# A change to a kernel

A Trainium2 kernel in raw Bass for eight cores. Each change is traced through the code before it is run; then its result is given, and at the end why.

## The inputs

From the reference program:

~~~python
kernel_name = 'mk_adaln_ffn_d4_seqx_r8_904e47'
~~~

The reference program's inputs, by name, type and shape, before any split over the cores:

~~~text
x: float32 [128, 32, 512]
cond_128: float32 [128, 128]
fside_S_0: float32 [32]
L0_cond_W0: float32 [128, 128]
L0_cond_b0: float32 [128]
L0_cond_W1: float32 [128, 128]
L0_cond_b1: float32 [128]
L0_cond_W2: float32 [128, 8]
L0_cond_b2: float32 [8]
L0_cond_weight: float32 [8, 32, 32, 1]
L0_cond_bias_k: float32 [8, 32]
L0_ffn_W: float32 [512, 512]
L0_ffn_bias: float32 [512]
L0_ffn_A: float32 [16, 16, 512]
L0_ffn_Bf: float32 [16, 512, 16]
L0_ffn_coeffs: float32 [16]
L0_ffn_scales: float32 [16]
L1_cond_weight: float32 [32, 8, 9]
L1_cond_c_weight: float32 [32, 128]
L1_ffn_router_w: float32 [4, 512]
L1_ffn_A: float32 [4, 16, 512]
L1_ffn_B: float32 [4, 512, 16]
L2_cond_W0: float32 [128, 128]
L2_cond_b0: float32 [128]
L2_cond_W1: float32 [128, 128]
L2_cond_b1: float32 [128]
L2_cond_W2: float32 [128, 8]
L2_cond_b2: float32 [8]
L2_cond_weight: float32 [8, 32, 32, 1]
L2_cond_bias_k: float32 [8, 32]
L2_ffn_weight: float32 [512, 512]
L2_ffn_bias: float32 [512]
L2_ffn_lora_A: float32 [3, 16, 512]
L2_ffn_lora_B: float32 [3, 512, 16]
L2_ffn_lora_start_indices: int32 [4]
L3_cond_weight: float32 [32, 8, 9]
L3_cond_c_weight: float32 [32, 128]
L3_ffn_inter_w: float32 [512, 2048]
L3_ffn_inter_b: float32 [2048]
L3_ffn_output_w: float32 [2048, 512]
L3_ffn_output_b: float32 [512]
~~~

## The kernel

This version passes the check below. Parts that the changes do not touch are left out, as marked.

~~~python
from contextlib import ExitStack
import numpy as np
import concourse.bass as bass
from concourse import mybir
F32 = mybir.dt.float32
F32R = mybir.dt.float32r
I32 = mybir.dt.int32
ALU = mybir.AluOpType
ACT = mybir.ActivationFunctionType
AXX = mybir.AxisListType.X
CORES = 8
P = 128
B_ALL, C, D = 128, 32, 512
B = B_ALL // CORES
ROWS = B * C
NB = P // C
T = B // NB
S = D // P
HALVES = 2
HR = ROWS // HALVES
HT = T // HALVES
HB = B // HALVES
G = 4
CG = C // G
KW = 9
PAD = KW // 2
SHIFTS = 3
MK = 8
COND = 128
E0, R = 16, 16
ER = E0 * R // P
# ... lines 32 to 34 left out
R2 = E2 * R
FF = 2048
FK = FF // P
GROUPS = 4
FG = FK // GROUPS
LORA1_SCALE = 4.0
PIECE = S * D
W0, W2 = 0, 1
PIECES = 2 + 2 * GROUPS
RAW_SLOTS, SPLIT_SLOTS, HID_SLOTS = 2, 4, 3
def up_piece(g):
    return 2 + 2 * g
def down_piece(g):
    return 3 + 2 * g
def columns(*fields):
    at, n = {}, 0
    for name, width in fields:
        at[name] = slice(n, n + width)
        n += width
    return at, n
FIRST, FIRST_W = columns(
# ... lines 56 to 59 left out
FIRST_PARTS = {"first": slice(0, FIRST["cw1"].start), "third": slice(FIRST["cw1"].start, FIRST_W)}
MIXP, MIXP_W = columns(("mask", NB), ("bk0", MK), ("bk2", MK), ("wk0", C * MK), ("ident", P), ("adapter", 1),
                       ("wk2", C * MK), ("lower", E1 * E1))
MIXP_PARTS = {"mix_a": slice(0, MIXP["wk2"].start), "mix_b": slice(MIXP["wk2"].start, MIXP_W)}
MERGE, MERGE_W = columns(("Bf0", D), ("A0", D), ("Bf1", D), ("A1", D))
MERGE_PARTS = {"merge0": slice(0, MERGE["A0"].stop), "merge1": slice(MERGE["Bf1"].start, MERGE_W)}
LATER, LATER_W = columns(("bias0", S), ("bias2", S), ("outb", S), ("interb", FK), ("A1", S * NF1), ("A2", S * R2))
LORA, LORA_W = columns(("B1", D), ("B2", D))
BANDS_W = 2 * SHIFTS * P
WIDE2 = D + R2
WARM = 10
SUM_W = 16
IDS, IDS_W = columns(("starts", 4), ("batch", B))
class Links:
    def __init__(self, eng, sem):
        self.eng, self.sem, self.n = eng, sem, 0
    def __call__(self, instruction):
        self.n += 1
        instruction.then_inc(self.sem, 1)
        self.eng.wait_ge(self.sem, self.n)
def program(nc, a, out):
    with ExitStack() as ctx:
        def sb(name, shape, dt=F32):
            return ctx.enter_context(nc.sbuf_tensor(name, shape, dt))
        def sem(name):
            return ctx.enter_context(nc.semaphore(name))
        def hi_lo(name, shape):
            return {part: sb(f"{name}_{part}", shape, F32R) for part in ("hi", "lo")}
        psum = ctx.enter_context(nc.psum_tensor("psum", [P, 8, 512], F32))
        first = sb("first_pack", [P, FIRST_W])
        mixp = sb("mix_pack", [P, MIXP_W])
        later = sb("later_pack", [P, LATER_W])
# ... lines 92 to 99 left out
        ones_r = sb("ones", [P, P], F32R)
        ones = ones_r[:].bitcast(F32)
# ... lines 102 to 117 left out
        rows_all = sb("rows", [P, T * WIDE2])
        rows = rows_all[:, 0:T * D].rearrange("p (t d) -> p t d", t=T)
# ... lines 120 to 137 left out
        w_sum, a2_sum = sb("chunks_summed", [P, D]), sb("a2_summed", [P, R2])
        sums = sb("weight_sums", [P, S + 1])
# ... lines 140 to 150 left out
        out_stored = sem("out_stored")
        h_done, ctx_done, att_done, merged = sem("h_done"), sem("ctx_done"), sem("att_done"), sem("merged")
        att_placed, conv_turned = sem("att_placed"), sem("conv_turned")
        spread_done, z0_done, mixed0 = sem("spread_done"), sem("z0_done"), sem("mixed0")
        turned, convolved = sem("turned"), sem("convolved")
        feat_done, sums_done, gated_turned = sem("feat_done"), sem("sums_done"), sem("gated_turned")
        delta, z_done, mid_mixed = sem("delta"), sem("z_done"), sem("mid_mixed")
        mixed2, up_done, down_done, summed = sem("mixed2"), sem("up_done"), sem("down_done"), sem("out_summed")
        h_gelu, att_exp, spread_kept = sem("h_gelu"), sem("att_exp"), sem("spread_kept")
        agg2_ready, prod2_ready, bias_added = sem("agg2_ready"), sem("prod2_ready"), sem("bias_added")
        w2_summed, a2_summed = sem("w2_summed"), sem("a2_summed")
        w0_hi, x_hi, win_hi = sem("w0_hi"), sem("x_hi"), sem("win_hi")
        gate_exp, gatedT_hi, sums_kept = sem("gate_exp"), sem("gatedT_hi"), sem("sums_kept")
        x2_hi, z_kept, midT_hi = sem("x2_hi"), sem("z_kept"), sem("midT_hi")
        conv_kept, feat_kept, conv3_hi = sem("conv_kept"), sem("feat_kept"), sem("conv3_hi")
        gelu, hid_hi = sem("gelu"), sem("hid_hi")
        piece_hi, small_hi = sem("piece_hi"), sem("small_hi")
# ... lines 168 to 174 left out
        midT_masked, midT_lo, x3_done = sem("midT_masked"), sem("midT_lo"), sem("x3_done")
        conv3_lo, hid_lo, out_done, chain = sem("conv3_lo"), sem("hid_lo"), sem("out_done"), sem("vector_chain")
        filled, w0_lo = sem("filled"), sem("w0_lo")
        small_split, pool_chain = sem("small_split"), sem("gpsimd_chain")
# ... lines 179 to 185 left out
        small_loras = lora[:], {k: v[:] for k, v in low2.items()}
        small_a2 = (later[:, LATER["A2"]].rearrange("p (s f) -> p s f", s=S), {k: v[:, :, D:] for k, v in w2.items()})
        BANDS, A2S, LORAS = 1, 2, 3
        def bank_pair(h):
            return psum[:, 4 + 2 * h:6 + 2 * h, :].rearrange("p k (s r) -> p (k s) r", s=S // 2)
        def win_ps(q):
            return psum[:, (q + 2) % T, :].rearrange("p (b m) -> p b m", b=NB)
        def conv_ps(q):
            return psum[:, 4 + q, :].rearrange("p (b m) -> p b m", b=NB)
        def feat_ps(h):
            return psum[:, 2, 0:HT * NF1].rearrange("p (t f) -> p t f", t=HT)
        def back_ps(q):
            return psum[:, (q + 2) % T, :].rearrange("p (b j o) -> p b j o", b=NB, j=S)
        def gatedT_ps(h):
            return psum[0:E1 * R, (3, 6)[h], 0:HR]
        def up_ps(f):
            return psum[:, (f + 2) % 4, :]
        def z_ps(t):
            return psum[:, 2 * (t % 2):2 * (t % 2) + 2, 0:WIDE2 // 2]
        def midT_ps(h):
            return psum[0:R2, (7, 0)[h], 0:HR]
        def res_half(h):
            return res[:, h * HB:(h + 1) * HB].rearrange("p b s c -> p s b c")
        def input_part(v, k, h):
            return v[:].rearrange("p (s b c) -> p s b c", s=S, c=C)[:, 2 * k:2 * k + 2, h * HB:(h + 1) * HB]
        def by_batch(v):
            return v.rearrange("p (b c) -> p b c", c=C)
        def piece_part(part, n, q):
            return w2[part][:, q, 0:D] if n == W2 else piece[part][n % SPLIT_SLOTS][:, q]
        def half(h):
            return slice(h * HR, (h + 1) * HR)
        def tile(q):
            return slice(q * P, (q + 1) * P)
        def quad(q):
            return slice(q * NB, (q + 1) * NB)
        def bias_diagonal(eng, part):
            return eng.tensor_tensor(
                diag[2][part].rearrange("p (t f) -> p t f", t=T), ident.unsqueeze(1).to_broadcast([P, T, P]),
                aggb_part[part][:, :, 1:2].bitcast(F32).to_broadcast([P, T, P]), ALU.mult)
        def mixing_products(eng, s, layer):
            return eng.tensor_tensor(
                prod, mixp[:, MIXP[f"wk{layer}"]].rearrange("p (o k) -> p o k", o=C).unsqueeze(1)
                .to_broadcast([P, T, C, MK]), att[:, :, s, :].unsqueeze(2).to_broadcast([P, T, C, MK]), ALU.mult)
        def mixing_matrix(eng, layer):
            eng.tensor_tensor(
                mix[layer][:].rearrange("p t (r o) -> p t r o", o=C),
                agg[:].unsqueeze(2).to_broadcast([P, T, NB, C]),
                mixp[:, MIXP["mask"]].unsqueeze(1).unsqueeze(3).to_broadcast([P, T, NB, C]), ALU.mult)\
                .then_inc(mix_ready, 1)
        block = ctx.enter_context(nc.Block())
        @block.sync
        def _(sp):
            def load(name, dst):
                sp.dma_start(dst, a[name]).then_inc(loaded[name], 16)
            def load_piece(n):
                sp.dma_start(raw[:, n % RAW_SLOTS].rearrange("p s f -> p (s f)"), a["pieces"][n])\
                    .then_inc(piece_loaded[n % RAW_SLOTS], 16)
            def load_first(part):
                sp.dma_start(first[:, FIRST_PARTS[part]], a["first"][:, FIRST_PARTS[part]])\
                    .then_inc(loaded[part], 16)
            def load_merge(name):
                part = MERGE_PARTS[name]
                sp.dma_start(merge[:, part], a["merge"][:, part]).then_inc(loaded[name], 16)
            def load_x(h):
                x = a["xT"][:, h * S * HR:(h + 1) * S * HR]
                sp.dma_start(res[:, h * HB:(h + 1) * HB].rearrange("p b s c -> p (b s c)"), x)\
                    .then_inc(loaded[f"x{h}"], 16)
            def load_mix(name):
                part = MIXP_PARTS[name]
                sp.dma_start(mixp[:, part], a["mixp"][:, part]).then_inc(loaded[name], 16)
            def load_w0(n):
                sp.dma_start(raw[:, W0, 2 * n:2 * n + 2].rearrange("p s f -> p (s f)"),
                             a["pieces"][W0][:, 2 * n * D:2 * (n + 1) * D]).then_inc(w0_loaded[n], 16)
            load_first("first")
            load_merge("merge0")
            load_merge("merge1")
            load_mix("mix_a")
            load("xr", rows_all[:, 0:T * D])
            for n in range(2):
                load_w0(n)
            for h in range(HALVES):
                load_x(h)
            load("bands", bands[:])
            load_first("third")
            load("later", later[:])
            load_mix("mix_b")
            load_piece(W2)
            load("lora", lora[:])
            sp.wait_ge(w0_lo, S)
            load_piece(up_piece(0))
            sp.wait_ge(piece_split, W2)
            sp.wait_ge(w2_summed, 1)
            load_piece(down_piece(0))
            for n in range(4, PIECES):
                sp.wait_ge(piece_split, n - 2)
                load_piece(n)
            for s in range(S - 1):
                sp.wait_ge(out_done, s + 1)
                sp.dma_start(out[:, s], rows[:, s]).then_inc(out_stored, 16)
            for h in range(HALVES):
                sp.wait_ge(out_done, S + h)
                sp.dma_start(out[:, S - 1, half(h)], rows[:, S - 1, half(h)]).then_inc(out_stored, 16)
            sp.wait_ge(out_stored, 16 * (S + 1))
        @block.gpsimd
        def _(pool):
            link = Links(pool, pool_chain)
            nc.gpsimd.memset(ones, 1.0).then_inc(filled, 1)
            for part in ("hi", "lo"):
                for end in (0, P + 1):
                    nc.gpsimd.memset(win[part][:, :, end:end + 1].bitcast(F32), 0.0).then_inc(filled, 1)
            nc.gpsimd.memset(midS[:].bitcast(F32), 0.0).then_inc(filled, 1)
            nc_sum = nc.gpsimd.tensor_tensor
            def small_low(n, src, parts):
                pool.wait_ge(small_hi, n)
                nc.gpsimd.tensor_tensor(parts["lo"], src, parts["hi"].bitcast(F32), ALU.subtract)\
                    .then_inc(small_split, 1)
            def piece_low(n):
                for q in range(S):
                    pool.wait_ge(piece_hi, S * (n - 1) + q + 1)
                    part = {k: piece_part(k, n, q) for k in piece}
                    last = nc.gpsimd.tensor_tensor(part["lo"], raw[:, n % RAW_SLOTS, q], part["hi"].bitcast(F32),
                                                   ALU.subtract)
                last.then_inc(piece_split, 1)
            pool.wait_ge(mix_ready, 1)
            pool.wait_ge(w0_lo, S)
            small_low(BANDS, *small_bands)
            pool.wait_ge(loaded["mix_b"], 16)
            mixing_products(nc.gpsimd, 1, 2).then_inc(prod2_ready, 1)
            piece_low(W2)
            small_low(A2S, *small_a2)
            piece_low(up_piece(0))
            small_low(LORAS, *small_loras)
            pool.wait_ge(agg2_ready, 1)
            mixing_matrix(nc.gpsimd, 2)
            pool.wait_ge(bias_split, 1)
            bias_diagonal(nc.gpsimd, "hi").then_inc(diag_hi, 1)
            bias_diagonal(nc.gpsimd, "lo").then_inc(diag_lo, 1)
            a2 = later[:, LATER["A2"]].rearrange("p (s f) -> p s f", s=S)
            link(nc_sum(a2_sum[:], a2[:, 0], a2[:, 1], ALU.add))
            link(nc_sum(a2_sum[:], a2_sum[:], a2[:, 2], ALU.add))
            nc_sum(a2_sum[:], a2_sum[:], a2[:, 3], ALU.add).then_inc(a2_summed, 1)
            pool.wait_ge(x2_lo, 2 * HALVES)
            for n in range(down_piece(0), PIECES):
                piece_low(n)
        @block.tensor
        def _(pe):
            def product(dst, lhsT, rhs, start=True, stop=True):
                return nc.tensor.matmul(dst, lhsT, rhs, start=start, stop=stop)
            TERMS = (("hi", "hi"), ("lo", "hi"), ("hi", "lo"))
            def turned_in(v, h):
                return {k: x[:].rearrange("p (s r) -> p s r", s=S)[:, :, half(h)] for k, x in v.items()}
            def hidden_layer(n, src):
                for s, layer in enumerate((0, 2)):
                    last = product(psum[:, n, s * B:(s + 1) * B], first[:, FIRST[f"W{n}_{layer}"]], src(s))
                last.then_inc(h_done, 1)
            def do_attention():
                pe.wait_ge(h_gelu, 2)
                for s, layer in enumerate((0, 2)):
                    last = product(psum[0:B, 2, s * MK:(s + 1) * MK], h1[:, s, :], first[:, FIRST[f"W2_{layer}"]])
                last.then_inc(att_done, 1)
            def keep_warm(n):
                for _ in range(n):
                    product(psum[:, 7, 0:P], ones, ones)
            def merge_rank(e, chunks):
                pe.wait_ge(bf_scaled, e + 1)
                for q in chunks:
                    last = product(psum[:, 4 + q, :], rank_in[e][:, tile(q)], rank_out[e], e == 0, e == ER - 1)
                    if e == ER - 1:
                        last.then_inc(merged, 1)
            def spread_bias(layer, bank, alone):
                pe.wait_ge(diag_hi, layer // 2 + 1)
                product(psum[:, bank, :], ones_r[:], diag[layer]["hi"], True, False)
                pe.wait_ge(diag_lo, layer // 2 + 1)
                return product(psum[:, bank, :], ones_r[:], diag[layer]["lo"], False, alone)
            def do_sums(bank):
                pe.wait_ge(w2_summed, 1)
                pe.wait_ge(a2_summed, 1)
                for s in range(S + 1):
                    w = w_sum[:, s * P:(s + 1) * P] if s < S else a2_sum[:]
                    last = product(psum[0:w.shape[1], bank, s * SUM_W:(s + 1) * SUM_W], w, ones[:, 0:SUM_W])
                last.then_inc(sums_done, 1)
            pe.wait_ge(filled, 1)
            keep_warm(WARM)
            pe.wait_ge(loaded["first"], 16)
            hidden_layer(0, lambda s: condT)
            keep_warm(2)
            pe.wait_ge(h_gelu, 1)
            hidden_layer(1, lambda s: h0[:, s, :])
            keep_warm(2)
            do_attention()
            keep_warm(4)
            pe.wait_ge(loaded["merge0"], 16)
            merge_rank(0, range(3))
            pe.wait_ge(att_ready, 1)
            product(psum[:, 3, 0:T * 2 * MK], first[0:B, FIRST["place"]],
                    att_tiles[:].rearrange("p t n k -> p (t n k)")).then_inc(att_placed, 1)
            merge_rank(0, range(3, S))
            pe.wait_ge(loaded["merge1"], 16)
            merge_rank(1, range(S))
            def do_mix0(s):
                for t in range(T):
                    last = product(psum[:, s, tile(t)], rows[:, t, tile(s)], mix[0][:, t, :], False, t == T - 1)
                last.then_inc(mixed0, 1)
            def do_z0(h, k, n):
                i, j = TERMS[n]
                pe.wait_ge(w0_lo if i == "lo" else w0_hi, k + 1)
                pe.wait_ge(x_lo if j == "lo" else x_hi, k + 1)
                for s in range(S):
                    if k == 0 and n == 0 and s % 2 == 0:
                        pe.wait_ge(w0_added, 2 * h + s // 2 + 1)
                    last = product(bank_pair(h)[:, s, :], piece[i][W0][:, k, tile(s)],
                                   act2[j][:, k * ROWS + h * HR:k * ROWS + (h + 1) * HR],
                                   k == 0 and n == 0 and s % 2 == 0, k == S - 1 and n == 2 and s % 2 == 1)
                    if k == S - 1 and n == 2 and s % 2:
                        last.then_inc(z0_done, 1)
            def do_turn(h, ready):
                pe.wait_ge(ready, S * (h + 1))
                for b in range(h * HB, (h + 1) * HB):
                    last = nc.tensor.transpose(win_ps(b // NB)[:, b % NB, :], res[:, b].rearrange("p s c -> p (s c)"),
                                               ident)
                    if b % NB == NB - 1:
                        last.then_inc(turned, 1)
            def do_conv(layer, q, terms=(0, 1, 2)):
                for n in terms:
                    i, j = TERMS[n]
                    pe.wait_ge(win_lo if j == "lo" else win_hi, T * layer + q + 1)
                    for d in range(SHIFTS):
                        last = product(conv_ps(q), band[i][:, layer, d, :], win[j][:, quad(q), d:d + P],
                                       n == 0 and d == 0, n == 2 and d == SHIFTS - 1)
                if 2 in terms:
                    last.then_inc(convolved, 1)
            def do_back(layer, q):
                pe.wait_ge(conv_based, T * layer + q + 1)
                for b in range(NB):
                    last = nc.tensor.transpose(back_ps(q)[:, b].rearrange("p j o -> p (j o)"),
                                               conv_pre[:, q % 2, b], ident)
                last.then_inc(conv_turned, 1)
# ... lines 423 to 434 left out
            for s in range(2):
                last = product(psum[:, 0, s * B:(s + 1) * B], first[:, FIRST[("cw1", "cw3")[s]]], condT)
            last.then_inc(ctx_done, 1)
            for k in range(S):
                for n in range(3):
                    do_z0(1, k, n)
            do_turn(0, x1_done)
            pe.wait_ge(small_split, BANDS)
            pe.wait_ge(filled, 5)
            do_conv(0, 0, (0, 1))
            pe.wait_ge(ctx_kept, 1)
            do_turn(1, x1_done)
            do_conv(0, 0, (2,))
            do_conv(0, 1)
            do_back(0, 0)
            do_conv(0, 2, (0,))
            do_back(0, 1)
            do_conv(0, 2, (1,))
            def do_feat(h):
                pe.wait_ge(conv_kept, HT * (h + 1))
                for t in range(HT):
                    for j in range(S):
                        last = product(feat_ps(h)[:, t, :], conv[:, j, tile(HT * h + t)],
                                       later[:, LATER["A1"]].rearrange("p (s f) -> p s f", s=S)[:, j, :],
                                       j == 0, j == S - 1)
                last.then_inc(feat_done, 1)
            def do_gated_turn(h):
                pe.wait_ge(gated_done, h + 1)
                for t in range(HT * h, HT * (h + 1)):
                    last = nc.tensor.transpose(gatedT_ps(h)[:, t % HT * P:(t % HT + 1) * P],
                                               gated[:, t].rearrange("p e r -> p (e r)"), ident)
                last.then_inc(gated_turned, 1)
            def do_delta(h):
                pe.wait_ge(gatedT_lo, h + 1)
                for s in range(S):
                    for part in ("hi", "lo"):
                        last = product(bank_pair(h)[:, s, :], low2[part][:, s * P:(s + 1) * P], gatedT[:, half(h)],
                                       part == "hi", part == "lo")
                    if s % 2:
                        last.then_inc(delta, 1)
            pe.wait_ge(loaded["later"], 16)
            do_feat(0)
            do_conv(0, 2, (2,))
            do_conv(0, 3)
            do_back(0, 2)
            do_gated_turn(0)
            do_back(0, 3)
            pe.wait_ge(small_split, LORAS)
            do_delta(0)
            do_feat(1)
            def do_z(t, parts=(0, 1)):
                x = turned_in(act2, t // HT)
                if t >= 2:
                    pe.wait_ge(z_kept, t - 1)
                for p in parts:
                    n = 0
                    for terms in (TERMS[:2], TERMS[2:]):
                        for k in range(S):
                            for i, j in terms:
                                pe.wait_ge(x2_lo if j == "lo" else x2_hi, 2 * (t // HT) + k // 2 + 1)
                                last = product(z_ps(t)[:, p, :], x[j][:, k, t % HT * P:(t % HT + 1) * P],
                                               w2[i][:, k, p * (WIDE2 // 2):(p + 1) * (WIDE2 // 2)],
                                               n == 0, n == 3 * S - 1)
                                n += 1
                if 1 in parts:
                    last.then_inc(z_done, 1)
            def do_mid_mix(h):
                pe.wait_ge(z_kept, HT * (h + 1))
                for t in range(HT):
                    last = product(midT_ps(h)[:, t * P:(t + 1) * P], z[:, HT * h + t, D:], mix[2][:, HT * h + t, :])
                last.then_inc(mid_mixed, 1)
            def do_mix2(h, chunks):
                for s in chunks:
                    for t in range(HT):
                        product(bank_pair(h)[:, s, t * P:(t + 1) * P], z[:, HT * h + t, s * P:(s + 1) * P],
                                mix[2][:, HT * h + t, :], s % 2 == 0 and t == 0, False)
            def do_adapters(h):
                pe.wait_ge(midT_lo, h + 1)
                for s in range(S):
                    for part in ("hi", "lo"):
                        last = product(bank_pair(h)[:, s, :], low2[part][:, D + s * P:D + (s + 1) * P],
                                       midS[:, half(h)], False, s % 2 == 1 and part == "lo")
                    if s % 2:
                        last.then_inc(mixed2, 1)
            pe.wait_ge(small_split, A2S)
            pe.wait_ge(piece_split, W2)
            do_z(0)
            do_gated_turn(1)
            pe.wait_ge(feat_kept, HALVES)
            do_z(1, (0,))
            do_delta(1)
            do_z(1, (1,))
            do_z(2)
            pe.wait_ge(x2_done, 2 * S)
            spread_bias(2, 6, True).then_inc(spread_done, 1)
            do_sums(4)
            pe.wait_ge(mix_ready, 2)
            do_mid_mix(0)
            do_z(3)
            pe.wait_ge(sums_kept, 1)
            do_mix2(0, range(S - 1))
            do_mid_mix(1)
            do_mix2(0, range(S - 1, S))
            do_adapters(0)
            pe.wait_ge(bias_added, HALVES)
            pe.wait_ge(spread_kept, 1)
            do_mix2(1, range(S))
            do_turn(0, x3_done)
            do_adapters(1)
            do_conv(1, 0)
            do_turn(1, x3_done)
            do_conv(1, 1)
            do_back(1, 0)
            do_conv(1, 2)
            do_back(1, 1)
            do_conv(1, 3)
            do_back(1, 2)
            def do_up(f, b0, b1):
                n = 0
                g = up_piece(f // FG)
                w = {k: x[g % SPLIT_SLOTS][:, :, f % FG * P:(f % FG + 1) * P] for k, x in piece.items()}
                v = {k: x[:].rearrange("p (j r) -> p j r", j=S)[:, :, b0 * C:b1 * C] for k, x in act2.items()}
                for i, k in TERMS:
                    if f < 2:
                        pe.wait_ge(conv3_lo if k == "lo" else conv3_hi, b1 // NB)
                    for j in range(S):
                        last = product(up_ps(f)[:, b0 * C:b1 * C], w[i][:, j, :], v[k][:, j], n == 0, n == 3 * S - 1)
                        n += 1
                return last
            def do_down(f, s):
                g = down_piece(f // FG)
                w = {k: x[g % SPLIT_SLOTS][:, f % FG, s * P:(s + 1) * P] for k, x in piece.items()}
                for n, (i, j) in enumerate(TERMS):
                    last = product(psum[:, 4 + s, :], w[i], hid[j][:, f % HID_SLOTS, :], f == 0 and n == 0,
                                   f == FK - 1 and n == 2)
                return last
# ... lines 571 to 577 left out
            for f in range(FK - 2):
# ... lines 579 to 583 left out
                if f % FG == 0:
                    pe.wait_ge(piece_split, down_piece(f // FG))
                pe.wait_ge(hid_lo, f + 1)
                for s in range(S):
# ... lines 588 to 594 left out
        def _(act):
            act.dma_start(ids[:], a["ids"]).then_inc(loaded["ids"], 16)
            act.wait_ge(filled, 1)
            nc.scalar.activation(scratch[:, 0:1], ones[:, 0:1], ACT.Gelu)
            def gelu_layer(n):
                act.wait_ge(loaded["first"], 16)
                act.wait_ge(h_done, n + 1)
                for s, layer in enumerate((0, 2)):
                    last = nc.scalar.activation((h0, h1)[n][:, s, :], psum[:, n, s * B:(s + 1) * B], ACT.Gelu,
                                                bias=first[:, FIRST[f"b{n}_{layer}"]])
                last.then_inc(h_gelu, 1)
            def w0_high(q):
                act.wait_ge(w0_added, q + 1)
                nc.scalar.copy(piece["hi"][W0][:, q], raw[:, W0, q]).then_inc(w0_hi, 1)
            def x_high(s):
                act.wait_ge(mixed0, s + 1)
                nc.scalar.copy(act2["hi"][:, s * ROWS:(s + 1) * ROWS], psum[:, s, :]).then_inc(x_hi, 1)
            gelu_layer(0)
            gelu_layer(1)
            nc.scalar.activation(scratch[:, 0:1], ones[:, 0:1], ACT.Exp)
            act.wait_ge(att_shifted, 1)
            nc.scalar.activation(att16[:], att16[:], ACT.Exp).then_inc(att_exp, 1)
            def keep_spread2(bank):
                act.wait_ge(spread_done, 1)
                nc.scalar.copy(spread2[:], psum[0:R2, bank, :]).then_inc(spread_kept, 1)
            def keep_sums(bank):
                act.wait_ge(sums_done, 1)
                nc.scalar.copy(sums[:, 0:S], psum[:, bank, 0:S * SUM_W].rearrange("p (s f) -> p s f", s=S)[:, :, 0])
                nc.scalar.copy(sums[0:R2, S:S + 1], psum[0:R2, bank, S * SUM_W:S * SUM_W + 1])\
                    .then_inc(sums_kept, 1)
            def small_high(name, src, parts):
                act.wait_ge(loaded[name], 16)
                nc.scalar.copy(parts["hi"], src).then_inc(small_hi, 1)
            act.wait_ge(bias_split, 1)
            for part, ready in (("hi", diag_hi), ("lo", diag_lo)):
                for t in range(T):
                    last = nc.scalar.activation(diag[0][part][:, t * P:(t + 1) * P], ident, ACT.Copy,
                                                scale=aggb_part[part][:, t, 0:1].bitcast(F32))
                last.then_inc(ready, 1)
            w0_high(0)
            x_high(0)
            w0_high(1)
# ... lines 637 to 641 left out
            def keep_win(layer, q):
                act.wait_ge(turned, T * layer + q + 1)
                nc.scalar.copy(win["hi"][:, quad(q), 1:P + 1], win_ps(q)).then_inc(win_hi, 1)
            def piece_high(n, chunks=range(S)):
                act.wait_ge(piece_loaded[n % RAW_SLOTS], 16 * ((n + 1) // RAW_SLOTS))
                if n == W0 + SPLIT_SLOTS:
                    act.wait_ge(z0_done, 2 * HALVES)
                elif n == W2 + SPLIT_SLOTS:
                    act.wait_ge(z_done, T)
                elif n > W2 + SPLIT_SLOTS:
                    act.wait_ge(down_done if n % 2 else up_done, FG * ((n - SPLIT_SLOTS - 2) // 2 + 1))
                for q in chunks:
                    nc.scalar.copy(piece_part("hi", n, q), raw[:, n % RAW_SLOTS, q]).then_inc(piece_hi, 1)
            def keep_conv(q):
                act.wait_ge(conv_turned, q + 1)
                nc.scalar.copy(conv[:, :, tile(q)].rearrange("p j (b o) -> p b j o", o=C), back_ps(q))\
                    .then_inc(conv_kept, 1)
            small_high("bands", *small_bands)
            piece_high(W2)
            small_high("later", *small_a2)
            piece_high(up_piece(0))
            for q in range(T):
                keep_win(0, q)
            small_high("lora", *small_loras)
            piece_high(down_piece(0), range(0, 1))
            keep_conv(0)
            piece_high(down_piece(0), range(1, 2))
            keep_conv(1)
            piece_high(down_piece(0), range(2, S))
            def exp_gates(h):
                act.wait_ge(gate_shifted, h + 1)
                nc.scalar.activation(gate[:, HT * h:HT * (h + 1)], gate[:, HT * h:HT * (h + 1)], ACT.Exp)\
                    .then_inc(gate_exp, 1)
            def keep_gated(h):
                act.wait_ge(gated_turned, h + 1)
                nc.scalar.copy(gatedT[0:E1 * R, half(h)], gatedT_ps(h)).then_inc(gatedT_hi, 1)
            def split_x2(h):
                for k in range(2):
                    act.wait_ge(x2_done, S * h + 2 * (k + 1))
                    nc.scalar.copy(input_part(act2["hi"], k, h), res_half(h)[:, 2 * k:2 * k + 2]).then_inc(x2_hi, 1)
            def keep_feat(h):
                act.wait_ge(feat_done, h + 1)
                nc.scalar.copy(feat[:, HT * h:HT * (h + 1), :], feat_ps(h)).then_inc(feat_kept, 1)
            keep_feat(0)
            exp_gates(0)
            keep_conv(2)
            keep_gated(0)
            keep_conv(3)
            split_x2(0)
            keep_feat(1)
            exp_gates(1)
            def keep_z(t):
                act.wait_ge(z_done, t + 1)
                nc.scalar.copy(z[:, t, :].rearrange("p (i f) -> p i f", i=2), z_ps(t)).then_inc(z_kept, 1)
            def split_midT(h):
                act.wait_ge(midT_masked, h + 1)
                nc.scalar.copy(midS[0:R2, half(h)], midT[:, half(h)]).then_inc(midT_hi, 1)
            act.wait_ge(filled, 6)
            keep_gated(1)
            nc.scalar.activation(table_load[:], ones[:, 0:1], ACT.Gelu_apprx_tanh)
            keep_z(0)
            split_x2(1)
            keep_z(1)
            keep_z(2)
            keep_spread2(6)
            keep_sums(4)
            split_midT(0)
            keep_z(3)
            split_midT(1)
            for q in range(T):
                keep_win(1, q)
            def conv3_high(q):
                act.wait_ge(conv_turned, T + q + 1)
                nc.scalar.copy(act2["hi"][:].rearrange("p (j r) -> p j r", j=S)[:, :, tile(q)]
                               .rearrange("p j (b o) -> p b j o", o=C), back_ps(q)).then_inc(conv3_hi, 1)
            for q in range(T):
                conv3_high(q)
            piece_high(up_piece(1))
            piece_high(down_piece(1))
            later_pieces = {FG: up_piece(2), FG + 2: down_piece(2), 2 * FG: up_piece(3), 2 * FG + 2: down_piece(3)}
            for f in range(FK):
                act.wait_ge(up_done, f + 1)
                if f >= 2:
                    act.wait_ge(hid_lo, f - 1)
                nc.scalar.activation(hidden[:, f % 2], up_ps(f), ACT.Gelu_apprx_tanh,
                                     bias=later[:, LATER["interb"]][:, f:f + 1]).then_inc(gelu, 1)
                act.wait_ge(gelu, f + 1)
                if f >= HID_SLOTS:
                    act.wait_ge(down_done, f - HID_SLOTS + 1)
                nc.scalar.copy(hid["hi"][:, f % HID_SLOTS], hidden[:, f % 2]).then_inc(hid_hi, 1)
                if f in later_pieces:
                    piece_high(later_pieces[f])
        @block.vector
        def _(dve):
            link = Links(dve, chain)
            dve.wait_ge(loaded["ids"], 16)
            link(nc.vector.tensor_copy(idf[:], ids[:]))
            batch = idf[:, IDS["batch"]]
            for n in range(4):
                start = idf[:, IDS["starts"]][:, n:n + 1]
                link(nc.vector.tensor_scalar(count[:], batch, start, None, ALU.is_ge) if n == 0 else
                     nc.vector.scalar_tensor_tensor(out=count[:], in0=batch, scalar=start, in1=count[:],
                                                    op0=ALU.is_ge, op1=ALU.add))
            dve.wait_ge(loaded["first"], 16)
            link(nc.vector.tensor_tensor(scale, scale, first[:, FIRST["scal"]], ALU.mult))
            def scale_rank(e):
                dve.wait_ge(loaded[f"merge{e}"], 16)
                nc.vector.tensor_scalar(rank_out[e], rank_out[e], scale[:, e:e + 1], None, ALU.mult)\
                    .then_inc(bf_scaled, 1)
            def mixed_biases():
                link(nc.vector.tensor_tensor(
                    bk_prod[:], mixp[:, MIXP["bk0"].start:MIXP["bk2"].stop].rearrange("p (n k) -> p n k", n=2)
                    .unsqueeze(1).to_broadcast([P, T, 2, MK]), att[:], ALU.mult))
                link(nc.vector.tensor_reduce(aggb[:], bk_prod[:], AXX, ALU.add))
                link(nc.vector.tensor_copy(aggb_part["hi"][:], aggb[:]))
                nc.vector.tensor_tensor(aggb_part["lo"][:], aggb[:], aggb_part["hi"][:].bitcast(F32),
                                        ALU.subtract).then_inc(bias_split, 1)
            def add_low_rank(q):
                dve.wait_ge(w0_loaded[q // 2], 16)
                dve.wait_ge(merged, q + 1)
                nc.vector.tensor_tensor(raw[:, W0, q], psum[:, 4 + q, :], raw[:, W0, q], ALU.add).then_inc(w0_added, 1)
            def weight_low(q):
                dve.wait_ge(w0_hi, q + 1)
                nc.vector.tensor_tensor(piece["lo"][W0][:, q], raw[:, W0, q], piece["hi"][W0][:, q].bitcast(F32),
                                        ALU.subtract).then_inc(w0_lo, 1)
            def x_low(s):
                dve.wait_ge(x_hi, s + 1)
                part = slice(s * ROWS, (s + 1) * ROWS)
                nc.vector.tensor_tensor(act2["lo"][:, part], psum[:, s, :], act2["hi"][:, part].bitcast(F32),
                                        ALU.subtract).then_inc(x_lo, 1)
# ... lines 772 to 811 left out
            nc.vector.tensor_scalar(ctxb[:], psum[:, 0, 0:2 * B].rearrange("p (n b) -> p n b", n=2),
                                    first[:, FIRST["fside"]], None, ALU.add).then_inc(ctx_kept, 1)
            def add_mixed_bias(h):
                for s in range(S):
                    last = nc.vector.scalar_tensor_tensor(
                        out=res_half(h)[:, s], in0=by_batch(psum[:, 6, half(h)]),
                        scalar=sums[:, s:s + 1], in1=res_half(h)[:, s], op0=ALU.mult, op1=ALU.add)
                last.then_inc(bias_added, 1)
            def residual(h, s, bias, done):
                nc.vector.scalar_tensor_tensor(out=res_half(h)[:, s], in0=by_batch(bank_pair(h)[:, s, :]), scalar=later[:, LATER[bias]][:, s:s + 1],
                                               in1=res_half(h)[:, s], op0=ALU.add, op1=ALU.add).then_inc(done, 1)
            def x1(h):
                dve.wait_ge(loaded[f"x{h}"], 16)
                for s in range(S):
                    dve.wait_ge(z0_done, 2 * h + s // 2 + 1)
                    residual(h, s, "bias0", x1_done)
            def split_win(layer, q):
                dve.wait_ge(win_hi, T * layer + q + 1)
                nc.vector.tensor_tensor(win["lo"][:, quad(q), 1:P + 1], win_ps(q),
                                        win["hi"][:, quad(q), 1:P + 1].bitcast(F32), ALU.subtract)\
                    .then_inc(win_lo, 1)
            def add_context(layer, q):
                dve.wait_ge(convolved, T * layer + q + 1)
                if T * layer + q >= 2:
                    dve.wait_ge(conv_turned, T * layer + q - 1)
                nc.vector.tensor_tensor(conv_pre[:, q % 2], conv_ps(q),
                                        ctxb[:, layer, quad(q)].unsqueeze(2).to_broadcast([P, NB, P]), ALU.add)\
                    .then_inc(conv_based, 1)
            dve.wait_ge(loaded["later"], 16)
            def sum_w2():
                dve.wait_ge(piece_loaded[W2], 16)
                link(nc.vector.tensor_tensor(w_sum[:], raw[:, W2, 0], raw[:, W2, 1], ALU.add))
                link(nc.vector.tensor_tensor(w_sum[:], w_sum[:], raw[:, W2, 2], ALU.add))
                nc.vector.tensor_tensor(w_sum[:], w_sum[:], raw[:, W2, 3], ALU.add).then_inc(w2_summed, 1)
            x1(0)
            sum_w2()
# ... lines 848 to 852 left out
            dve.wait_ge(prod2_ready, 1)
            nc.vector.tensor_reduce(agg[:], prod, AXX, ALU.add).then_inc(agg2_ready, 1)
            add_context(0, 1)
            add_context(0, 2)
            def gates(h):
# ... lines 858 to 860 left out
                other = logit.unsqueeze(2).to_broadcast([P, HT, E1, E1])
                dve.wait_ge(feat_kept, h + 1)
                nc.vector.tensor_tensor(ge[:, ts], other, each, ALU.is_ge)
                nc.vector.tensor_tensor(gt[:, ts], other, each, ALU.is_gt)
# ... lines 865 to 883 left out
            def split_gated(h):
                dve.wait_ge(gatedT_hi, h + 1)
                nc.vector.tensor_tensor(gatedT[E1 * R:P, half(h)], gatedT_ps(h),
                                        gatedT[0:E1 * R, half(h)].bitcast(F32), ALU.subtract).then_inc(gatedT_lo, 1)
            def x2(h):
                for s in range(S):
                    dve.wait_ge(delta, 2 * h + s // 2 + 1)
                    nc.vector.tensor_tensor(res_half(h)[:, s], by_batch(bank_pair(h)[:, s, :]), res_half(h)[:, s],
                                            ALU.add).then_inc(x2_done, 1)
                for k in range(2):
                    dve.wait_ge(x2_hi, 2 * h + k + 1)
                    part = {i: v[:].rearrange("p (s b c) -> p s b c", s=S, c=C)
                            [:, 2 * k:2 * k + 2, h * HB:(h + 1) * HB] for i, v in act2.items()}
                    nc.vector.tensor_tensor(part["lo"], res_half(h)[:, 2 * k:2 * k + 2], part["hi"].bitcast(F32),
                                            ALU.subtract).then_inc(x2_lo, 1)
# ... lines 899 to 906 left out
            def mask_mid(h):
                dve.wait_ge(mid_mixed, h + 1)
                link(nc.vector.scalar_tensor_tensor(out=midT[:, half(h)], in0=spread2[:, half(h)],
                                                    scalar=sums[0:R2, S:S + 1], in1=midT_ps(h), op0=ALU.mult,
                                                    op1=ALU.add))
                nc.vector.tensor_tensor(midT[:, half(h)].rearrange("p (b o) -> p b o", o=C),
                                        midT[:, half(h)].rearrange("p (b o) -> p b o", o=C),
                                        chosen[:, h * HB:(h + 1) * HB].unsqueeze(2).to_broadcast([R2, HB, C]),
                                        ALU.mult).then_inc(midT_masked, 1)
            def split_mid(h):
                dve.wait_ge(midT_hi, h + 1)
                nc.vector.tensor_tensor(midS[P // 2:P // 2 + R2, half(h)], midT[:, half(h)],
                                        midS[0:R2, half(h)].bitcast(F32), ALU.subtract).then_inc(midT_lo, 1)
            def x3(h):
                for s in range(S):
                    dve.wait_ge(mixed2, 2 * h + s // 2 + 1)
                    residual(h, s, "bias2", x3_done)
            dve.wait_ge(sums_kept, 1)
            dve.wait_ge(spread_done, 1)
            add_mixed_bias(0)
            add_mixed_bias(1)
            dve.wait_ge(spread_kept, 1)
            mask_mid(0)
            split_mid(0)
            mask_mid(1)
            dve.wait_ge(bias_added, HALVES)
            x3(0)
            split_mid(1)
            split_win(1, 0)
            x3(1)
            split_win(1, 1)
            add_context(1, 0)
            split_win(1, 2)
            split_win(1, 3)
            def split_conv(q):
                dve.wait_ge(conv3_hi, q + 1)
                part = {k: v[:].rearrange("p (j r) -> p j r", j=S)[:, :, tile(q)].rearrange("p j (b o) -> p b j o", o=C)
                        for k, v in act2.items()}
                nc.vector.tensor_tensor(part["lo"], back_ps(q), part["hi"].bitcast(F32), ALU.subtract)\
                    .then_inc(conv3_lo, 1)
# ... lines 947 to 956 left out
            def store_ready(s, part, batches):
                nc.vector.scalar_tensor_tensor(out=by_batch(rows[:, s, part]), in0=by_batch(psum[:, 4 + s, part]),
                                               scalar=later[:, LATER["outb"]][:, s:s + 1], in1=res[:, batches, s],
                                               op0=ALU.add, op1=ALU.add).then_inc(out_done, 1)
            for s in range(S - 1):
                dve.wait_ge(summed, s + 1)
# ... lines 963 to 966 left out
def by_position(w):
    return w.reshape(w.shape[:-1] + (P, S))
def shared_inputs(i):
# ... lines 970 to 976 left out
    f["b2"] = np.tile(np.concatenate([i["L0_cond_b2"], i["L2_cond_b2"]]), (P, 1))
    part = np.arange(P)
    f["cw1"], f["cw3"] = (np.tile(i[f"L{n}_cond_c_weight"].T, (1, S)) for n in (1, 3))
    f["fside"] = np.tile(i["fside_S_0"], S).reshape(P, 1)
    f["in_tile"] = (part[:, None] // NB == np.arange(T)).astype(np.float32)
    f["place"] = (part[:, None] % NB == part // C).astype(np.float32)
    m = {"mask": (part[:, None] // C == np.arange(NB)).astype(np.float32), "ident": np.eye(P, dtype=np.float32),
         "adapter": (part // R + 2).astype(np.float32).reshape(P, 1),
         "lower": np.tile(np.tril(np.ones((E1, E1), np.float32), -1).reshape(1, -1), (P, 1))}
    for n in (0, 2):
        m[f"bk{n}"] = np.tile(i[f"L{n}_cond_bias_k"].T, (NB, 1))
        m[f"wk{n}"] = np.tile(i[f"L{n}_cond_weight"][..., 0].transpose(2, 1, 0).reshape(C, C * MK), (NB, 1))
    def chunked(w):
        return by_position(w.reshape(ER, P, D)).transpose(1, 0, 3, 2).reshape(P, ER * D)
# ... lines 991 to 996 left out
    later = {"bias0": i["L0_ffn_bias"].reshape(P, S), "bias2": i["L2_ffn_bias"].reshape(P, S),
             "outb": i["L3_ffn_output_b"].reshape(P, S), "interb": i["L3_ffn_inter_b"].reshape(FK, P).T,
             "A1": by_position(a1).transpose(1, 2, 0).reshape(P, S * NF1),
             "A2": by_position(i["L2_ffn_lora_A"].reshape(R2, D)).transpose(1, 2, 0).reshape(P, S * R2)}
    def low_rank_out(w, rank):
        return by_position(w.transpose(0, 2, 1).reshape(rank, D)).transpose(0, 2, 1).reshape(rank, D)
    b1 = low_rank_out(i["L1_ffn_B"], E1 * R)
    b2 = np.concatenate([low_rank_out(i["L2_ffn_lora_B"], R2), np.zeros((P // 2 - R2, D), np.float32)])
    lora = {"B1": np.tile(b1, (2, 1)), "B2": np.tile(b2, (2, 1))}
# ... lines 1006 to 1016 left out
    def turned_weight(w):
        return w.reshape(P, S, P, S).transpose(2, 3, 1, 0).reshape(P, PIECE)
# ... lines 1019 to 1021 left out
    for n in range(GROUPS):
        pieces += [up[n], down[n]]
    def pack(fields, at, rows=P):
        return np.concatenate([np.asarray(fields[name]).reshape(rows, -1) for name in at], axis=1)
    return {"first": (f, FIRST), "mixp": pack(m, MIXP), "merge": pack(g, MERGE), "later": pack(later, LATER),
            "lora": pack(lora, LORA), "bands": bands.reshape(P, BANDS_W), "pieces": np.stack(pieces),
            "starts": i["L2_ffn_lora_start_indices"]}
def core_inputs(i, shared, core):
    own = slice(core * B, (core + 1) * B)
    x = by_position(i["x"][own])
    f, at = shared["first"]
    fields = dict(f, condT=i["cond_128"][own].T)
    ids = np.concatenate([shared["starts"], np.arange(core * B, (core + 1) * B, dtype=np.int32)])
    got = {n: v for n, v in shared.items() if n not in ("first", "starts")}
    got["first"] = np.concatenate([np.asarray(fields[name]).reshape(P, -1) for name in at], axis=1)
    got["ids"] = np.tile(ids.astype(np.int32), (R2, 1))
    got["xr"] = x.reshape(T, NB, C, P, S).transpose(1, 2, 0, 4, 3).reshape(P, T * D)
    got["xT"] = x.transpose(2, 0, 3, 1).reshape(P, S * ROWS)
    return {n: np.ascontiguousarray(v) for n, v in got.items()}
def kernel(**inputs):
# ... lines 1042 to 1047 left out
    args = {n.removeprefix("in_"): nc.dram_tensor(n, v.shape, mybir.dt.from_np(v.dtype), kind="ExternalInput").ap()
            for n, v in maps[0].items()}
    out = nc.dram_tensor("out", (P, S, ROWS), F32, kind="ExternalOutput").ap()
# ... lines 1051 to 1055 left out
~~~

## The check

Each version is built for the chip and then run in the instruction-level simulator with its race detector on. The run must end, and the outputs must be finite and agree with the reference within bounds. A version can fail by a data race, a semaphore race, a deadlock, NaN or inf, wrong values, a read of memory that it has not written, or a refusal by the build. The simulator fills memory that was never written with NaN and refuses most reads of bytes that still belong to an earlier tile.

## Change 1, to the kernel above

~~~diff
--- before.py
+++ after.py
@@ -196,6 +196,8 @@
             return psum[:, 2, 0:HT * NF1].rearrange("p (t f) -> p t f", t=HT)
         def back_ps(q):
             return psum[:, (q + 2) % T, :].rearrange("p (b j o) -> p b j o", b=NB, j=S)
+        def sums_ps(s):
+            return psum[:, 2, ROWS // 2 + s * SUM_W:ROWS // 2 + (s + 1) * SUM_W]
         def gatedT_ps(h):
             return psum[0:E1 * R, (3, 6)[h], 0:HR]
         def up_ps(f):
@@ -279,12 +281,11 @@
             for n in range(4, PIECES):
                 sp.wait_ge(piece_split, n - 2)
                 load_piece(n)
-            for s in range(S - 1):
+            for s in range(0, S - 1, 2):
                 sp.wait_ge(out_done, s + 1)
                 sp.dma_start(out[:, s], rows[:, s]).then_inc(out_stored, 16)
-            for h in range(HALVES):
-                sp.wait_ge(out_done, S + h)
-                sp.dma_start(out[:, S - 1, half(h)], rows[:, S - 1, half(h)]).then_inc(out_stored, 16)
+            sp.wait_ge(out_done, S)
+            sp.dma_start(out[:, S - 1, half(0)], rows[:, S - 1, half(0)]).then_inc(out_stored, 16)
             sp.wait_ge(out_stored, 16 * (S + 1))
         @block.gpsimd
         def _(pool):
@@ -313,6 +314,10 @@
             mixing_products(nc.gpsimd, 1, 2).then_inc(prod2_ready, 1)
             piece_low(W2)
             small_low(A2S, *small_a2)
+            a2 = later[:, LATER["A2"]].rearrange("p (s f) -> p s f", s=S)
+            link(nc_sum(a2_sum[:], a2[:, 0], a2[:, 1], ALU.add))
+            link(nc_sum(a2_sum[:], a2_sum[:], a2[:, 2], ALU.add))
+            nc_sum(a2_sum[:], a2_sum[:], a2[:, 3], ALU.add).then_inc(a2_summed, 1)
             piece_low(up_piece(0))
             small_low(LORAS, *small_loras)
             pool.wait_ge(agg2_ready, 1)
@@ -320,10 +325,6 @@
             pool.wait_ge(bias_split, 1)
             bias_diagonal(nc.gpsimd, "hi").then_inc(diag_hi, 1)
             bias_diagonal(nc.gpsimd, "lo").then_inc(diag_lo, 1)
-            a2 = later[:, LATER["A2"]].rearrange("p (s f) -> p s f", s=S)
-            link(nc_sum(a2_sum[:], a2[:, 0], a2[:, 1], ALU.add))
-            link(nc_sum(a2_sum[:], a2_sum[:], a2[:, 2], ALU.add))
-            nc_sum(a2_sum[:], a2_sum[:], a2[:, 3], ALU.add).then_inc(a2_summed, 1)
             pool.wait_ge(x2_lo, 2 * HALVES)
             for n in range(down_piece(0), PIECES):
                 piece_low(n)
@@ -357,13 +358,12 @@
                 product(psum[:, bank, :], ones_r[:], diag[layer]["hi"], True, False)
                 pe.wait_ge(diag_lo, layer // 2 + 1)
                 return product(psum[:, bank, :], ones_r[:], diag[layer]["lo"], False, alone)
-            def do_sums(bank):
-                pe.wait_ge(w2_summed, 1)
-                pe.wait_ge(a2_summed, 1)
-                for s in range(S + 1):
+            def do_sums(chunks):
+                for s in chunks:
                     w = w_sum[:, s * P:(s + 1) * P] if s < S else a2_sum[:]
-                    last = product(psum[0:w.shape[1], bank, s * SUM_W:(s + 1) * SUM_W], w, ones[:, 0:SUM_W])
-                last.then_inc(sums_done, 1)
+                    last = product(sums_ps(s)[0:w.shape[1]], w, ones[:, 0:SUM_W])
+                if S in chunks:
+                    last.then_inc(sums_done, 1)
             pe.wait_ge(filled, 1)
             keep_warm(WARM)
             pe.wait_ge(loaded["first"], 16)
@@ -447,9 +447,9 @@
             do_conv(0, 0, (2,))
             do_conv(0, 1)
             do_back(0, 0)
-            do_conv(0, 2, (0,))
+            do_conv(0, 2, (0, 1))
             do_back(0, 1)
-            do_conv(0, 2, (1,))
+            do_conv(0, 2, (2,))
             def do_feat(h):
                 pe.wait_ge(conv_kept, HT * (h + 1))
                 for t in range(HT):
@@ -474,13 +474,18 @@
                         last.then_inc(delta, 1)
             pe.wait_ge(loaded["later"], 16)
             do_feat(0)
-            do_conv(0, 2, (2,))
             do_conv(0, 3)
             do_back(0, 2)
+            pe.wait_ge(feat_kept, 1)
+            pe.wait_ge(w2_summed, 1)
+            do_sums(range(S - 1))
             do_gated_turn(0)
+            pe.wait_ge(a2_summed, 1)
+            do_sums(range(S - 1, S + 1))
             do_back(0, 3)
             pe.wait_ge(small_split, LORAS)
             do_delta(0)
+            pe.wait_ge(sums_kept, 1)
             do_feat(1)
             def do_z(t, parts=(0, 1)):
                 x = turned_in(act2, t // HT)
@@ -527,11 +532,9 @@
             do_z(2)
             pe.wait_ge(x2_done, 2 * S)
             spread_bias(2, 6, True).then_inc(spread_done, 1)
-            do_sums(4)
             pe.wait_ge(mix_ready, 2)
             do_mid_mix(0)
             do_z(3)
-            pe.wait_ge(sums_kept, 1)
             do_mix2(0, range(S - 1))
             do_mid_mix(1)
             do_mix2(0, range(S - 1, S))
@@ -617,11 +620,11 @@
             def keep_spread2(bank):
                 act.wait_ge(spread_done, 1)
                 nc.scalar.copy(spread2[:], psum[0:R2, bank, :]).then_inc(spread_kept, 1)
-            def keep_sums(bank):
+            def keep_sums():
                 act.wait_ge(sums_done, 1)
-                nc.scalar.copy(sums[:, 0:S], psum[:, bank, 0:S * SUM_W].rearrange("p (s f) -> p s f", s=S)[:, :, 0])
-                nc.scalar.copy(sums[0:R2, S:S + 1], psum[0:R2, bank, S * SUM_W:S * SUM_W + 1])\
-                    .then_inc(sums_kept, 1)
+                for s in range(S):
+                    nc.scalar.copy(sums[:, s:s + 1], sums_ps(s)[:, 0:1])
+                nc.scalar.copy(sums[0:R2, S:S + 1], sums_ps(S)[0:R2, 0:1]).then_inc(sums_kept, 1)
             def small_high(name, src, parts):
                 act.wait_ge(loaded[name], 16)
                 nc.scalar.copy(parts["hi"], src).then_inc(small_hi, 1)
@@ -663,11 +666,9 @@
             for q in range(T):
                 keep_win(0, q)
             small_high("lora", *small_loras)
-            piece_high(down_piece(0), range(0, 1))
             keep_conv(0)
-            piece_high(down_piece(0), range(1, 2))
             keep_conv(1)
-            piece_high(down_piece(0), range(2, S))
+            piece_high(down_piece(0), range(0, 2))
             def exp_gates(h):
                 act.wait_ge(gate_shifted, h + 1)
                 nc.scalar.activation(gate[:, HT * h:HT * (h + 1)], gate[:, HT * h:HT * (h + 1)], ACT.Exp)\
@@ -683,9 +684,12 @@
                 act.wait_ge(feat_done, h + 1)
                 nc.scalar.copy(feat[:, HT * h:HT * (h + 1), :], feat_ps(h)).then_inc(feat_kept, 1)
             keep_feat(0)
+            piece_high(down_piece(0), range(2, 3))
             exp_gates(0)
+            piece_high(down_piece(0), range(3, S))
             keep_conv(2)
             keep_gated(0)
+            keep_sums()
             keep_conv(3)
             split_x2(0)
             keep_feat(1)
@@ -704,7 +708,6 @@
             keep_z(1)
             keep_z(2)
             keep_spread2(6)
-            keep_sums(4)
             split_midT(0)
             keep_z(3)
             split_midT(1)
@@ -731,6 +734,10 @@
                 nc.scalar.copy(hid["hi"][:, f % HID_SLOTS], hidden[:, f % 2]).then_inc(hid_hi, 1)
                 if f in later_pieces:
                     piece_high(later_pieces[f])
+            act.wait_ge(out_done, 2)
+            act.dma_start(out[:, 1], rows[:, 1]).then_inc(out_stored, 16)
+            act.wait_ge(out_done, S + 1)
+            act.dma_start(out[:, S - 1, half(1)], rows[:, S - 1, half(1)]).then_inc(out_stored, 16)
         @block.vector
         def _(dve):
             link = Links(dve, chain)
~~~

### Trace

1. Hunks in order.
 - `sums_ps(s)` is new: PSUM bank 2, columns 256+16s to 272+16s.
 - SP stores: chunks 0 and 2, then half 0 of chunk 3. The wait `16 * (S + 1)` stays.
 - Pool: the three `a2_sum` adds move ahead of `piece_low(up_piece(0))`.
 - `do_sums(chunks)` loses its waits and writes bank 2 instead of bank 4.
 - PE layer-0 convolution: term 1 of chunk 2 goes before `do_back(0, 1)`, and term 2 goes before `do_feat(0)`.
 - PE: sums are placed around `do_gated_turn(0)`, with waits on `feat_kept`, `w2_summed`, `a2_summed` and `sums_kept`. The late `do_sums(4)` and the wait before `do_mix2(0, ...)` go.
 - ACT: `keep_sums()` copies S+1 single columns and moves from after `keep_spread2(6)` to after `keep_gated(0)`.
 - ACT: `piece_high(down_piece(0), ...)` is regrouped. Two stores are issued at its end.

2. Stores. `range(0, S - 1, 2)` with S=4 gives s=0 and s=2, waiting for `out_done` 1 and 3. SP then waits 4 for half 0. ACT waits 2 for chunk 1 and 5 for half 1. That is 5 DMAs of 16, so 80, equal to `16 * (S + 1)`. Only the full total is waited on, so no partial count from either queue can pass it. Every region of `out` is written once.

3. Pool move. Do the adds read loaded data? `small_low(A2S, ...)` waits `small_hi` 2, which ACT increments after `act.wait_ge(loaded["later"], 16)`, so `later` has landed. The adds are linked by `pool_chain`, and the last increments `a2_summed`. `a2_sum` has its own allocation and no earlier reader. The order of `piece_split` stays 1, 2, 3.

4. Convolution order. Terms 0 and 1 use `win_hi`; term 2 waits `win_lo` 3. Could term 2 before `do_feat(0)` wait on something that needs feat? `add_context(0, 2)` waits `convolved` 3 and stands before `gates` on DVE, with `add_context(0, 1)` in front among the last lines. The split of window 2 must therefore come no later than the omitted lines ahead of these, and needs only `keep_win(0, 2)`. That closes it. `convolved` still rises in order 1, 2, 3, 4.

5. Regrouped piece 3. `piece_high(3, ...)` waits `piece_loaded[1]` at 16·(4//2)=32, the second load into raw slot 1. SP issues it after `piece_split` 1 and `w2_summed`. Chunks 0–1, 2 and 3 keep `piece_hi` at 9 to 12. Pool reaches piece 3 only after `x2_lo` 4. No cycle appears.

6. Bank 2 occupants. `feat_ps` covers columns 0:HT*NF1. `gatedT` halves 0:E1*R and E1*R:P imply E1*R=64, and NF1's definition is left out; 64 features plus 4 gates per tile would give 136 columns, below 256. Even an overlap would be harmless here: `pe.wait_ge(feat_kept, 1)` precedes the sums and `pe.wait_ge(sums_kept, 1)` precedes `do_feat(1)`. The sums columns end at 256+80=336, inside the bank. Each sum is one start/stop matmul, so clearing bits in the bank destroys no open group: `do_feat(0)` has ended.

7. Are there readers of bank 2 during the sums? ACT's `keep_feat(0)` has finished. DVE's gates wait on `feat_kept`, which follows the SBUF copy; part of that function is left out. PE writes banks 3, 1, 4 and 5 between `sums_done` and `sums_kept`, not bank 2. The later `do_z(1, (0,))` waits `feat_kept` 2, and `do_feat(1)` itself followed `sums_kept`.

8. Deadlock around the sums. PE order: back 2, sums 0–2, gated turn, sums 3–4, back 3, delta 0, wait for `sums_kept`. ACT order: feat 0, piece chunk 2, exp, piece chunk 3, conv 2, gated 0, sums, conv 3. `keep_sums` needs `sums_done`, which needs `a2_summed` from Pool before `piece_low(up_piece(0))`, and `w2_summed` from DVE right after `x1(0)`. `gated_done` needs `exp_gates(0)`, which does not wait on the sums. Everything can advance.

9. Removed PE wait before `do_mix2(0, ...)`. It guarded bank 4 against the old sums read. Banks 4 and 5 were last read by `x2(0)`, and PE has passed `pe.wait_ge(x2_done, 2 * S)`. The z reads are covered by `z_kept` 2 in `do_mid_mix(0)`. That side is closed.

10. What else did `sums_kept` order? DVE has `dve.wait_ge(sums_kept, 1)`, `dve.wait_ge(spread_done, 1)`, then `add_mixed_bias(0)`. Its input is `in0=by_batch(psum[:, 6, half(h)])`, a DVE read of bank 6. ACT's `keep_spread2(6)` also waits only `spread_done` 1 and reads `psum[0:R2, bank, :]`, again bank 6. In the old order ACT ran `keep_spread2(6)` and then `keep_sums(4)`; the Trainium skill's PSUM page states that the ScalarE queue is strict FIFO, so DVE's wait on `sums_kept` held it behind the spread copy. Now `sums_kept` becomes 1 before `do_feat(1)`, long before `spread_done`, and holds nothing there.

11. Does another wait separate them? `dve.wait_ge(spread_kept, 1)` stands after both `add_mixed_bias` calls. On ACT nothing waits for `bias_added` before `keep_spread2(6)`. PE's waits on `bias_added` and `spread_kept` protect only its later writes. So eight DVE reads of bank 6, all 128 partitions, are unordered with the ACT read of partitions 0:R2.

12. Can they meet in time? Both are released by the same increment. ACT may first finish `keep_z(2)`, two banks wide, while DVE begins its eight instructions of 256 columns each. The ACT copy of 512 columns plausibly falls inside that span. Both only read, so no address is overwritten. The Trainium skill's PSUM page, however, says that ScalarE and VectorE on one bank and quadrant at once collide, reads against reads included, and return wrong data. The quadrant of partitions 0–31 is shared.

13. Remaining new accesses. `sums[:, s:s + 1]` and `sums[0:R2, S:S + 1]` are written before `sums_kept`; DVE reads them after it. `mask_mid` reads `spread2` after `spread_kept`. Single-column fp32 reads of PSUM by ScalarE are legal.

14. Weighing. Counts, stores, bank 2 and progress all close. The one open place is bank 6, where moving `keep_sums` removed the implied order between `keep_spread2(6)` and `add_mixed_bias`. No write is involved, so a pass remains possible if the check ignores two reads. The forecast is a PSUM bank conflict between ACT and DVE on bank 6.

Verdict before the run: it fails with a data race (chance of passing: 35 in 100).

### Result

The version failed with a data race.

~~~text
PsumBankConflict: PSUM bank conflict (core 0): Activation READ(psum) and the earlier DVE READ(psum) both use PSUM bank 6, partitions 0-31, and nothing orders them: the earlier instruction is DVE instruction #103 and engine Activation is only synchronized with DVE instructions through #95.
Prior Instruction I-1832 : DVE TensorScalarPtr out=[dt.float32@residual_set+1120:[[2048, 128], [128, 8], [1, 32]]] in=[dt.float32@psum_set+3328:[[4096, 128], [1, 256]], dt.float32@weight_sums_set+3:[[5, 128], [1, 1]], dt.float32@residual_set+1120:[[2048, 128], [128, 8], [1, 32]]] op0=AluOpType.mult reverse0=False op1=AluOpType.add reverse1=False apply_transpose=False is_tensor_scalar_addr=False is_scalar_tensor_tensor=True is_tensor_tensor_scan=False negate_second_output=False  update:S[bias_added]++1
Current Instruction I-1468 : ACT TensorCopy wait:S[spread_done]>=1 out=[dt.float32@aggb_spread2_set:[[512, 48], [1, 512]]] in=[dt.float32@psum_set+3072:[[4096, 48], [1, 512]]]  update:S[spread_kept]++1
~~~

## Trying a fix

Step 10 names it. DVE #103 reads psum offset 3328 = 6·512+256 with weight_sums+3: the last read of `add_mixed_bias(1)`. Activation, ordered through #95, knows none of the eight. The current read is `keep_spread2(6)`; `add_mixed_bias` must await `spread_kept`.

~~~diff
--- before.py
+++ after.py
@@ -930,8 +930,7 @@
                     residual(h, s, "bias2", x3_done)
             dve.wait_ge(sums_kept, 1)
-            dve.wait_ge(spread_done, 1)
+            dve.wait_ge(spread_kept, 1)
             add_mixed_bias(0)
             add_mixed_bias(1)
-            dve.wait_ge(spread_kept, 1)
             mask_mid(0)
             split_mid(0)
~~~

`spread_kept` rises when the ACT copy completes, so all eight DVE reads follow it; the copy itself waited for `spread_done`. No cycle appears: `keep_spread2(6)` needs `keep_z(2)` and PE's spread, neither of which waits for `bias_added`. `mask_mid(0)` stays behind the same wait, and no count changes. The remaining risk is a later fault hidden so far, for instance in the stores split over SP and ACT, whose total is still 80. Chance of passing: 92 in 100.

The patched version passed the check.

The run confirms that waiting for `spread_kept` before `add_mixed_bias(0)` clears the conflict and that no other fault showed; it was a simulator run, not one on a chip. The patch cures the fault. It makes DVE's bias instructions wait for the ACT copy of bank 6, and it takes back no line of the change. Making ACT wait for `bias_added` 2 before `keep_spread2(6)` is another place to mend; it was not run.

## Why change 1 failed

The deciding rule is on the Trainium skill's PSUM page: two engines that access one bank and quadrant at the same time conflict, even when both only read. Before the change, ACT queued `keep_sums(4)` behind `keep_spread2(6)`, so DVE's wait on `sums_kept` kept the two reads apart. A run on a chip could go wrong: overlapping reads raise `PSUM_COLLISION` and mostly return wrong data. Whether they overlap there was not run.

The trace in hindsight. The forecast was right, by the true cause. Steps 10 and 11 decided it, and they hold.

Step 7 is false where it says "PE writes banks 3, 1, 4 and 5 between `sums_done` and `sums_kept`". `do_gated_turn(0)` writes bank 3 before the sums that increment `sums_done`; afterwards come only bank 1 (`do_back(0, 3)`) and banks 4 and 5 (`do_delta(0)`). Its conclusion about bank 2 stands.

Step 14's doubt, "if the check ignores two reads", is settled: it reports them. Steps 4, 7 and 8 leaned partly on left-out lines, and step 6's 136 columns on a guessed `NF1`. The patched version passed, so the check found no second fault behind the first.

To carry over. When a copy and its semaphore move earlier on an in-order engine, list every waiter on that semaphore and ask which earlier instruction of that engine the wait also covered. Include PSUM banks that two engines only read.
